# A change to a kernel

A Trainium2 kernel in raw Bass. Each change is traced through the code before it is run; then its result is given, and at the end why.

## The inputs

From the reference program:

~~~python
kernel_name = 'mk_conv_seq_d2_conv_nchw128_r2_251faa'
~~~

The reference program's inputs, by name, type and shape:

~~~text
x: float32 [8, 64, 64, 64]
L0_conv_k_td: float32 [9, 64, 64]
L0_conv_k_dt: float32 [9, 64, 64]
L0_conv_k_lr: float32 [9, 64, 64]
L0_conv_k_rl: float32 [9, 64, 64]
L1_conv_w_fc1: float32 [16, 64]
L1_conv_ln1_w: float32 [16]
L1_conv_ln1_b: float32 [16]
L1_conv_w_fc2: float32 [1600, 16]
L1_conv_ln2_w: float32 [64]
L1_conv_ln2_b: float32 [64]
L1_conv_w_expand: float32 [256, 64]
L1_conv_w_shrink: float32 [64, 256]
L1_conv_grn_gamma: float32 [256]
L1_conv_grn_beta: float32 [256]
~~~

## The kernel

This version passes the check below. Parts that the changes do not touch are left out, as marked.

~~~python
import math
from contextlib import ExitStack
import concourse.bass as bass
from concourse import mybir
F32 = mybir.dt.float32
F32R = mybir.dt.float32r
BF16 = mybir.dt.bfloat16
ALU = mybir.AluOpType
ACT = mybir.ActivationFunctionType
AX = mybir.AxisListType
P = 128
B, C, H, W = 8, 64, 64, 64
TAPS = 9
REACH = 2
OFFSETS = 2 * REACH + 1
WP, HP = W // 2, H // 2
PADDED = WP + 2 * REACH
LINE = B * WP
UNROLL = 12
ROWS_A_LOAD = 4
# ... lines 21 to 26 left out
CR, CE = C // 4, 4 * C
HALVES = CE // P
# ... lines 29 to 31 left out
UNITS = 2 * B
ROWS = HP // 2
UCOLS = ROWS * W
CROWS = ROWS // 2
COLS = CROWS * W
SUBS = 2
STAT_COLS = UCOLS // 4 // SUBS
XW, XJ = W + K - 1, HP + 2
PE_TAPS = [(1, s) for s in range(K)]
DVE_TAPS = [("cross", 0), ("cross", 1), ("cross", 3), ("cross", 4), ("up", 0), ("up", 4), ("down", 0), ("down", 4),
# ... lines 42 to 44 left out
ACT_TAPS = [MIDDLE + SIDES, MIDDLE[::-1] + SIDES]
def build(nc, x, k_td, k_dt, k_lr, k_rl, fc1, ln1_w, ln1_b, fc2, ln2_w, ln2_b,
          expand, shrink, gamma, beta, out):
    with ExitStack() as ctx:
        ctx.enter_context(nc.allow_non_contiguous_dma(reason="small parameters and rows of images"))
        psum = ctx.enter_context(nc.psum_tensor("psum", [P, 8, 512], F32))
        bank = [psum[:, i, :] for i in range(8)]
        def sb(name, shape, dt=F32):
            return ctx.enter_context(nc.sbuf_tensor(name, shape, dt))
        kept = dict(
            x=sb("x", [P, B, HP, W]),
            ident=sb("ident", [P, P]),
            ident_half=sb("ident_half", [P, C]),
            centre=sb("centre", [P, 2, C]),
# ... lines 59 to 65 left out
            expand_t=sb("expand_t", [P, HALVES, P]),
            shrink_t=sb("shrink_t", [P, HALVES, C]),
            ln2=sb("ln2", [P, 2]),
            gamma=sb("gamma", [P, HALVES]),
            beta=sb("beta", [P, HALVES]),
# ... lines 71 to 74 left out
def scans(nc, bank, kept, x, kernels, fc1, ln1_w, ln1_b, fc2, ln2_w, ln2_b,
          expand, shrink, gamma, beta):
    ident = kept["ident"]
# ... lines 78 to 80 left out
    with ExitStack() as ctx:
        def sb(name, shape, dt=F32):
            return ctx.enter_context(nc.sbuf_tensor(name, shape, dt))
# ... lines 84 to 97 left out
        ln2 = kept["ln2"]
# ... lines 99 to 123 left out
        def line(s, r):
            image = by_w if s < 2 else by_h
# ... lines 126 to 147 left out
        def _(sp):
# ... lines 149 to 174 left out
            for h in range(2):
                sp.dma_start(fc2_in[C * h:C * h + C, :],
                             fc2.rearrange("(c t) r -> c (t r)", t=K * K)).then_inc(params, 16)
                sp.dma_start(expand_in[:, :, h, :],
                             expand.rearrange("(m o) c -> o m c", m=HALVES)).then_inc(params, 16)
# ... lines 180 to 184 left out
            sp.dma_start(kept["gamma"][:, :], gamma.rearrange("(m o) -> o m", m=HALVES)).then_inc(params, 16)
            sp.dma_start(kept["beta"][:, :], beta.rearrange("(m o) -> o m", m=HALVES)).then_inc(params, 16)
            for i, v in enumerate((ln1_w, ln1_b)):
                sp.dma_start(kept["ln1_wb"][:, i, :],
                             v.rearrange("(a r) -> a r", a=1).to_broadcast([B, CR])).then_inc(params, 16)
# ... lines 190 to 193 left out
        def _(pool):
            pool.memset(ident[:, :], 0.0).then_inc(ident_zero, 1)
# ... lines 196 to 200 left out
            pool.memset(kept["centre"][:, :, :], 0.0).then_inc(consts, 1)
# ... lines 202 to 204 left out
            pool.affine_select(out=own, in_=own, compare_op=ALU.is_ge, fill=0.0, base=0,
                               pattern=[[-CR, T_GROUP]], channel_multiplier=1).then_inc(mask_step, 1)
            pool.wait_ge(mask_step, 2)
            pool.affine_select(out=own, in_=own, compare_op=ALU.is_ge, fill=0.0, base=CR - 1,
                               pattern=[[CR, T_GROUP]], channel_multiplier=-1).then_inc(mask_step, 1)
# ... lines 210 to 216 left out
            def add_line(n, last_line):
                pool.wait_ge(line_done, n)
                pool.wait_ge(summed, n - first[3])
                pool.tensor_tensor(line_sum, line_sum, last_line, ALU.add).then_inc(summed, 1)
# ... lines 221 to 228 left out
            pool.tensor_copy(line_sum, line(3, W - 1)).then_inc(summed, 1)
# ... lines 230 to 232 left out
        def _(act):
            def spread(i, n, part):
                g, p, v = part // 2, part % 2, n % STAGES
                load = STAGES * i + n
                rows = (by_w[:, :, ROWS_A_LOAD * load:ROWS_A_LOAD * (load + 1), :] if isinstance(i, int) else
# ... lines 238 to 245 left out
            def turn(r, j, hp, count):
                if count is not None:
                    act.wait_ge(line_done, count)
                for p in range(2):
# ... lines 250 to 254 left out
                    src = (by_w[C * p:C * p + C, :, r, :] if isinstance(r, int) else
                           by_w[C * p:C * p + C, :, bass.ds(r, 1), :].rearrange("c b a i -> c b (a i)"))
                    act.activation(dst, src, ACT.Copy).then_inc(turned, 1)
# ... lines 258 to 287 left out
            act.activation(kept["expand_t"][:, :, :],
                           prep_ps[0][:, 0:HALVES * P].rearrange("p (m o) -> p m o", m=HALVES), ACT.Copy)
            n = T_GROUPS - 1
            act.activation(kept["fc2_t"][:, 0:n, :], prep_ps[2][:, 0:n * P].rearrange("k (g c) -> k g c", c=P), ACT.Copy)
            act.activation(kept["fc2_t"][0:CR, n, :], prep_ps[2][0:CR, n * P:(n + 1) * P], ACT.Copy)
            act.wait_ge(line_done, first[3])
            act.activation(kept_line(3, W - 1), line(3, W - 1), ACT.Copy)
        @block.vector
        def _(dve):
# ... lines 297 to 303 left out
            def split_low(s):
                dve.tensor_tensor(taps_lo[:, s, :, :], taps[:, s, :, :, :].rearrange("p d o c -> p d (o c)"),
                                  taps_hi[:, s, :, :].bitcast(F32), ALU.subtract).then_inc(taps_ready, 1)
            def split_later(s):
                dve.wait_ge(later_high, s)
                split_low(s)
# ... lines 310 to 313 left out
            split_low(0)
            def prepare_constants():
                dve.wait_ge(consts, 1)
                dve.memset(kept["pick"][0:C, SUBS - 1:SUBS], 1.0 / C)
                dve.memset(kept["pick"][C:P, 2 * SUBS - 1:2 * SUBS], 1.0 / C)
                dve.wait_ge(ident_ready, 1)
                dve.tensor_tensor(kept["ident_half"][:, :], ident[:, 0:C], ident[:, C:P], ALU.add)
                dve.wait_ge(params, 16 * N_PARAMS)
                for hp in range(2):
                    half = slice(C * hp, C * hp + C)
                    dve.tensor_scalar(kept["centre"][half, hp, :], ident[half, half], 1.0 / C, ln2[half, 0:1],
                                      ALU.subtract, ALU.mult)
            part = slice(REACH, REACH + WP)
            as_lines = lambda t: t.rearrange("p (b i) -> p b i", b=B)
            def keep_line(s, k, slot):
                made = (slot + 1) % SLOTS
                dve.wait_ge(low_ready, first[s] + k + 1)
                dve.tensor_tensor(kept_line(s, row_of(s, k)), line_hi[:, made, :, part].bitcast(F32),
                                  line_lo[:, made, :, part].bitcast(F32), ALU.add).then_inc(line_done, 1)
            def high(s, k, slot):
# ... lines 334 to 339 left out
                dve.scalar_tensor_tensor(out=line_hi[:, (slot + 1) % SLOTS, :, part],
                                         in0=as_lines(line_ps[slot][:, 0:LINE]), scalar=0.0,
                                         in1=x_line, op0=ALU.max, op1=ALU.add).then_inc(high_ready, 1)
            def low(s, k, slot):
# ... lines 344 to 346 left out
                dve.scalar_tensor_tensor(out=line_lo[:, (slot + 1) % SLOTS, :, part],
                                         in0=as_lines(line_ps[slot][:, 0:LINE]), scalar=0.0,
                                         in1=as_lines(rest[:, slot % 2, :]), op0=ALU.max,
                                         op1=ALU.add).then_inc(low_ready, 1)
# ... lines 351 to 380 left out
        def _(pe):
            def main_product(s, k, slot):
# ... lines 383 to 385 left out
                for d in range(OFFSETS):
                    mm = pe.matmul(line_ps[slot][:, 0:LINE], taps_hi[:, s, d, :],
                                   line_hi[:, slot, :, d:d + WP], start=(d == 0), stop=(d == OFFSETS - 1))
                mm.then_inc(main_done, 1)
            def low_products(s, k, slot):
# ... lines 391 to 397 left out
                for d in range(OFFSETS):
                    mm = pe.matmul(line_ps[slot][:, 0:LINE], taps_hi[:, s, d, :],
                                   line_lo[:, slot, :, d:d + WP], start=False, stop=(d == OFFSETS - 1),
                                   skip_group_check=True)
                mm.then_inc(low_done, 1)
# ... lines 403 to 414 left out
            def prepare():
                pe.wait_ge(params, 16 * N_PARAMS)
                pe.wait_ge(ident_ready, 1)
                for m in range(HALVES):
                    pe.transpose(prep_ps[0][:, m * P:(m + 1) * P],
                                 expand_in[:, m, :, :].rearrange("o a c -> o (a c)"), ident[:, :])
                for m in range(HALVES):
                    pe.transpose(prep_ps[1][:, m * C:(m + 1) * C], shrink_in[:, m * P:(m + 1) * P], ident[0:C, 0:C])
                pe.transpose(prep_ps[1][:, HALVES * C:HALVES * C + CR], fc1_in[:, :, :].rearrange("r a c -> r (a c)"),
                             ident[0:CR, 0:CR])
                for g in range(T_GROUPS):
                    n = min(P, K * K * CR - g * P)
                    mm = pe.transpose(prep_ps[2][0:n, g * P:(g + 1) * P], fc2_in[:, g * P:g * P + n], ident[:, :])
                mm.then_inc(prep_mm, 1)
# ... lines 429 to 439 left out
def block_two(nc, psum, kept, out):
    x = kept["x"]
    conv_ps, exp_ps, out_ps, stat_ps = psum[:, 0:4, :], psum[:, 4:6, :], psum[:, 6, :], psum[:, 7, :]
    acc = conv_ps.rearrange("p (u c) (j w) -> p u (c j) w", u=2, w=W)
    with ExitStack() as ctx:
        def sb(name, shape, dt=F32):
            return ctx.enter_context(nc.sbuf_tensor(name, shape, dt))
        def sem(name):
            return ctx.enter_context(nc.semaphore(name))
        N_DVE, N_ACT = len(DVE_TAPS) + 1, len(ACT_TAPS[0])
        PART_STEPS = N_ACT - 1
        VAR_STEPS = 2
        WIDE = 3
        INNERS = 2
        EXP_SETS = 2
        LAST = UNITS - 1
        FREE_CONV = 4 * (LAST - 1)
        RESP_STEPS = 5
        x_hi = sb("x_hi", [P, 2, ROWS, XW], F32R)
        x_lo = sb("x_lo", [P, 2, ROWS, XW], F32R)
        dyn_hi = sb("dyn_hi", [P, 2, len(PE_TAPS), 2, C], F32R)
# ... lines 461 to 468 stand in the diff
        var = sb("var", [P, STAT_COLS])
        std = sb("std", [P, STAT_COLS])
        rstd = sb("rstd", [P, 2, STAT_COLS])
        rstd_wide = sb("rstd_wide", [P, UCOLS])
# ... lines 473 to 479 stand in the diff
        expand_bias = sb("expand_bias", [P, HALVES])
        out_bias = sb("out_bias", [P, 1])
        eps_col = sb("eps_col", [P, 1])
        pooled = sb("pooled", [P, B])
        hid = sb("hid", [B, 3, CR])
        hid_each = squares[0:B, 0:T_GROUP * CR].rearrange("b (t r) -> b t r", t=T_GROUP)
        hid_stat = sb("hid_stat", [B, 4])
        hid_own = squares[:, 256:256 + T_GROUP * B].rearrange("p (t b) -> p t b", t=T_GROUP)
# ... lines 488 to 492 left out
        rstd_dram = nc.dram_tensor("rstd_dram", [2, P, STAT_COLS], F32, kind="Internal").ap()
        pads = sem("pads")
        weights_mm = sem("weights_mm")
# ... lines 496 to 498 left out
        hid_var = sem("hid_var")
        hid_sd = sem("hid_sd")
# ... lines 501 to 510 left out
        conv_done = sem("conv_done")
        tap_step = sem("tap_step")
        prod_ready = sem("prod_ready")
        part_step = sem("part_step")
# ... lines 515 to 522 left out
        spread_made = sem("spread_made")
        wide_done = sem("wide_done")
        normed_ready = sem("normed_ready")
        exp_done = sem("exp_done")
        gelu_done = sem("gelu_done")
        energy_ready = sem("energy_ready")
        energy_summed = sem("energy_summed")
# ... lines 530 to 535 left out
        SLOTS_RUN = range(-1, UNITS)
        def place(u, kind, col):
            b, h = u // 2, u % 2
            dw = col - 2
            w0, w1 = max(0, -dw), min(W, W - dw)
            j0, j1 = ROWS * h, ROWS * (h + 1)
            if kind == "up":
                lo = max(j0, 1)
                return (x[:, b, lo - 1:j1 - 1, w0 + dw:w1 + dw], slice(lo - j0, ROWS), slice(w0, w1),
                        tap_all[:, col, b:b + 1])
            if kind == "down":
                hi = min(j1, HP - 1)
                return (x[:, b, j0 + 1:hi + 1, w0 + dw:w1 + dw], slice(0, hi - j0), slice(w0, w1),
                        tap_all[:, (K - 1) * K + col, b:b + 1])
            return crossed[:, h, :, w0 + dw:w1 + dw], slice(0, ROWS), slice(w0, w1), tap_cross[:, col, b:b + 1]
        def exp_set(e):
            first = 4 if e < FREE_CONV else (4, 0)[(e - FREE_CONV) % EXP_SETS]
            return psum[:, first:first + 2, :]
        def out_bank(k):
            if k < 2 * (LAST - 3):
                return out_ps
# ... lines 557 to 562 stand in the diff
        @block.sync
        def _(sp):
            o = out.rearrange("b c (j p) w -> b p c j w", p=2)
            def cross(u):
                b, h = u // 2, u % 2
                if u >= 2:
                    sp.wait_ge(tap_step, N_DVE * (u - 1))
                lo, hi = max(ROWS * h - 1, 0), min(ROWS * (h + 1) + 1, HP)
                sp.dma_start(crossed[0:C, h, ROWS - (ROWS * (h + 1) - 1 - lo):ROWS, :],
                             x[C:P, b, lo:ROWS * (h + 1) - 1, :]).then_inc(crossed_loaded[h], 16)
                sp.dma_start(crossed[C:P, h, 0:hi - ROWS * h - 1, :],
                             x[0:C, b, ROWS * h + 1:hi, :]).then_inc(crossed_loaded[h], 16)
            def store(u):
                b, j = u // 2, ROWS * (u % 2)
                sp.wait_ge(finished, 2 * (u + 1))
                for p in range(2):
                    sp.dma_start(o[b, p][:, j:j + ROWS, :], x[C * p:C * p + C, b, j:j + ROWS, :]).then_inc(stored, 16)
            def store_chunk(u, c):
                b, j = u // 2, ROWS * (u % 2) + CROWS * c
                sp.wait_ge(finished, 2 * u + c + 1)
                for p in range(2):
                    sp.dma_start(o[b, p][:, j:j + CROWS, :], x[C * p:C * p + C, b, j:j + CROWS, :]).then_inc(stored, 16)
            def spread_rstd(u):
# ... lines 586 to 592 left out
                rows = rstd_dram[u % 2].rearrange("(g q) n -> g (q n)", g=4)
                for h in range(2):
                    mine = rows[:, SUBS * h * STAT_COLS:SUBS * (h + 1) * STAT_COLS].rearrange("(a g) n -> a g n", a=1)
                    sp.dma_start(rstd_wide[C * h:C * h + C, :].rearrange("p (g n) -> p g n", g=4),
                                 mine.to_broadcast([C, 4, SUBS * STAT_COLS])).then_inc(rstd_spread, 16)
            cross(0)
            for s in SLOTS_RUN:
                if s - 1 in range(UNITS):
# ... lines 601 to 603 left out
                if s + 2 < UNITS:
# ... lines 605 to 607 left out
            for u in range(LAST - 1, UNITS):
                for c in range(2):
                    store_chunk(u, c)
            sp.wait_ge(stored, 32 * (UNITS + 2))
        @block.gpsimd
        def _(pool):
            for t in (x_hi, x_lo):
                for w in (0, W + 2):
                    pool.memset(t[:, :, :, w:w + 2].bitcast(F32), 0.0)
            pool.memset(eps_col[:, :], EPS).then_inc(pads, 1)
            def split_high(u):
                pool.wait_ge(conv_done, 2 * (u - 1))
                pool.tensor_copy(x_hi[:, u % 2, :, 2:2 + W],
                                 x[:, u // 2, ROWS * (u % 2):ROWS * (u % 2 + 1), :]).then_inc(xhi_ready, 1)
            def split_low(u):
                pool.wait_ge(xhi_ready, u + 1)
                pool.tensor_tensor(x_lo[:, u % 2, :, 2:2 + W], x[:, u // 2, ROWS * (u % 2):ROWS * (u % 2 + 1), :],
                                   x_hi[:, u % 2, :, 2:2 + W].bitcast(F32), ALU.subtract).then_inc(xlo_ready, 1)
            def add_part(u, rows, cols, other):
                dst = part[:, u % 2, rows, cols]
# ... lines 628 to 634 stand in the diff
            def make_dyn(b):
                shape = [P, 2 * len(PE_TAPS), C]
                diagonal = kept["ident_half"][:, :].rearrange("p (a c) -> p a c", a=1).to_broadcast(shape)
                if b >= 2:
                    pool.wait_ge(conv_done, 4 * (b - 1))
                for t, full in ((tap_hi, dyn_hi), (tap_lo, dyn_lo)):
                    t = t[:, b, :, :].bitcast(F32).rearrange("p t (o a) -> p (t o) a", a=1).to_broadcast(shape)
                    last = pool.tensor_tensor(full[:, b % 2, :, :, :].rearrange("p t o c -> p (t o) c"),
                                              diagonal, t, ALU.mult)
                last.then_inc(dyn_ready, 1)
            def norm(u):
                pool.wait_ge(rstd_spread, 32 * (u + 1))
                if u > 0:
                    pool.wait_ge(exp_done, 4 * u)
                image = inner[:, u % INNERS, :, :].rearrange("p j w -> p (j w)")
                pool.tensor_tensor(normed[:, :], image, rstd_wide[:, :], ALU.mult).then_inc(normed_ready, 1)
# ... lines 651 to 657 stand in the diff
                                     row.to_broadcast([P, 4, 2, C])).then_inc(spread_made, 1)
            for s in range(UNITS):
                e = s - 2
                if e >= 0:
                    norm(e)
                for n in range(1, N_ACT):
                    add_product(s, n)
                if s + 2 < UNITS:
                    split_high(s + 2)
                    split_low(s + 2)
# ... lines 668 to 672 left out
        def _(act):
            def split_high(u):
                act.activation(x_hi[:, u % 2, :, 2:2 + W], x[:, u // 2, ROWS * (u % 2):ROWS * (u % 2 + 1), :],
                               ACT.Copy).then_inc(xhi_ready, 1)
            def product(u, n):
                src, rows, cols, weight = place(u, *ACT_TAPS[u % 2][n])
                if n == 0:
                    if u > 1:
                        act.wait_ge(tap_step, N_DVE * (u - 1))
                    dst = part[:, u % 2, rows, cols]
                else:
                    if u >= 1:
                        act.wait_ge(part_step, PART_STEPS * (u - 1) + n)
                    dst = prod[:, n - 1, rows, cols]
                act.activation(dst, src, ACT.Copy, scale=weight).then_inc(prod_ready, 1)
            def square(u):
                act.wait_ge(tap_step, N_DVE * (u + 1))
                if u > 0:
                    act.wait_ge(stats_done, u)
                act.activation(squares[:, :], inner[:, u % INNERS, :, :].rearrange("p j w -> p (j w)"),
                               ACT.Square).then_inc(squared, 1)
            def square_mean(u):
                act.wait_ge(stats_done, u + 1)
                act.activation(mean_sq[:, :], stat_ps[:, 0:STAT_COLS], ACT.Square).then_inc(mean_squared, 1)
            def root(u):
# ... lines 698 to 700 left out
                act.activation(std[:, :], var[:, :], ACT.Sqrt, bias=eps_col[:, :]).then_inc(std_ready, 1)
            def root_energy(b):
                act.wait_ge(energy_summed, b + 1)
                if b > 0:
                    act.wait_ge(resp_step, RESP_STEPS * b)
# ... lines 706 to 714 stand in the diff
                act.wait_ge(gelu_done, 4 * u + 2 * (m + 1))
                if h == 0 and b > 0:
                    act.wait_ge(energy_summed, b)
# ... lines 718 to 735 stand in the diff
                if n in range(UNITS):
                    add_squares(n, 1)
                if w in range(UNITS):
                    square(w)
                if s + 1 < UNITS:
                    product(s + 1, 0)
                if w in range(UNITS):
                    square_mean(w)
                    root(w)
                if n in range(UNITS) and n % 2 == 1:
                    root_energy(n // 2)
                for i, between in enumerate(((1, 2), (), (3, 4), ())):
                    if e in range(UNITS):
                        gelu(e, i // 2, i % 2)
                    if i == 1 and e in range(UNITS):
                        add_squares(e, 0)
# ... lines 752 to 762 stand in the diff
                    add_squares(LAST - 1, 0)
            for i in range(4):
                gelu(LAST, i // 2, i % 2)
            root_energy(B - 1)
        @block.vector
        def _(dve):
            n_chain = [0]
            def link(ins):
                n_chain[0] += 1
                ins.then_inc(chain, 1)
                dve.wait_ge(chain, n_chain[0])
            def split_low(u):
                dve.wait_ge(xhi_ready, u + 1)
                dve.tensor_tensor(x_lo[:, u, :, 2:2 + W], x[:, 0, ROWS * u:ROWS * (u + 1), :],
                                  x_hi[:, u, :, 2:2 + W].bitcast(F32), ALU.subtract).then_inc(xlo_first, 1)
            def make_dyn():
                shape = [P, 2 * len(PE_TAPS), C]
                diagonal = kept["ident_half"][:, :].rearrange("p (a c) -> p a c", a=1).to_broadcast(shape)
                for t, full, ready in ((tap_hi, dyn_hi, dyn_first), (tap_lo, dyn_lo, dyn_ready)):
                    t = t[:, 0, :, :].bitcast(F32).rearrange("p t (o a) -> p (t o) a", a=1).to_broadcast(shape)
                    dve.tensor_tensor(full[:, 0, :, :, :].rearrange("p t o c -> p (t o) c"),
                                      diagonal, t, ALU.mult).then_inc(ready, 1)
            def add_part(u):
                dve.wait_ge(part_step, PART_STEPS * (u + 1))
                dve.wait_ge(tap_step, N_DVE * u + N_DVE - 1)
                if u >= INNERS:
                    dve.wait_ge(normed_ready, u - INNERS + 1)
                dve.scalar_tensor_tensor(out=inner[:, u % INNERS, :, :], in0=part[:, u % 2, :, :], scalar=1.0,
# ... lines 791 to 815 stand in the diff
                    dve.wait_ge(std_ready, u)
                squares_mean = stat_ps[:, STAT_COLS:2 * STAT_COLS]
                dve.tensor_tensor(var[:, :], squares_mean, mean_sq[:, :], ALU.subtract).then_inc(var_step, 1)
                dve.wait_ge(var_step, VAR_STEPS * u + 1)
                dve.scalar_tensor_tensor(out=var[:, :], in0=var[:, :], scalar=0.0, in1=squares_mean, op0=ALU.max,
                                         op1=ALU.min).then_inc(var_step, 1)
            def make_rstd(u):
                dve.wait_ge(std_ready, u + 1)
                if u > 1:
                    dve.wait_ge(rstd_stored[u % 2], 16 * (u // 2))
# ... lines 826 to 844 stand in the diff
                dve.wait_ge(resp_mean, b + 1)
                dve.tensor_scalar(resp[:, 2, 0:1], resp_col(b), EPS, None, ALU.add).then_inc(resp_step, 1)
                dve.wait_ge(resp_step, n + 1)
                dve.reciprocal(resp[:, 3, 0:1], resp[:, 2, 0:1]).then_inc(resp_step, 1)
                dve.wait_ge(resp_step, n + 2)
                gamma, factor = (gamma_ps, factor_ps) if b < B - 1 else (kept["gamma"][:, :], resp[:, 5, :])
                dve.scalar_tensor_tensor(out=resp[:, 4, :], in0=resp[:, 1, :], scalar=resp[:, 3, 0:1],
                                         in1=gamma, op0=ALU.mult, op1=ALU.mult).then_inc(resp_step, 1)
                dve.wait_ge(resp_step, n + 3)
                dve.tensor_scalar(factor, resp[:, 4, :], 1.0, None, ALU.add).then_inc(resp_step, 1)
                dve.wait_ge(resp_step, n + 4)
                shape = [P, HALVES, C]
                dve.tensor_tensor(shrink_now[:, :, :], kept["shrink_t"][:, :, :],
                                  factor.rearrange("p (m a) -> p m a", a=1).to_broadcast(shape),
                                  ALU.mult).then_inc(resp_step, 1)
            def finish(u, c):
                k = 2 * u + c
                b, j = u // 2, ROWS * (u % 2) + CROWS * c
                dve.wait_ge(out_done, k + 1)
# ... lines 864 to 869 stand in the diff
            link(dve.memset(crossed[C:P, 1, ROWS - 1, :], 0.0))
            dve.wait_ge(pool_mm, 1)
            link(dve.tensor_reduce(hid_stat[:, 0:1], out_ps[0:B, 0:CR], AX.X, ALU.add))
            link(dve.tensor_scalar(hid_stat[:, 0:1], hid_stat[:, 0:1], 1.0 / CR, None, ALU.mult))
# ... lines 874 to 880 stand in the diff
                                          in1=kept["ln1_wb"][:, 0, :], op0=ALU.mult, op1=ALU.mult))
            shape = [B, T_GROUP, CR]
            dve.tensor_tensor(hid_each[:, :, :], hid[:, 2:3, :].to_broadcast(shape),
                              kept["ln1_wb"][:, 1:2, :].to_broadcast(shape), ALU.add).then_inc(hid_ready, 1)
            dve.wait_ge(pool_mm, 2)
            shape = [P, T_GROUP, B]
            dve.tensor_tensor(hid_own[:, :, :],
# ... lines 888 to 893 stand in the diff
            for pi in range(2):
                half = slice(C * pi, C * pi + C)
                for po in range(2):
                    row = pi - po + 2
                    last = dve.tensor_copy(tap[half, :, :, po].rearrange("p b s -> p s b"),
                                           tap_all[half, row * K:(row + 1) * K, :])
            link(last)
            link(dve.tensor_copy(tap_hi[:, :, :, :], tap[:, :, :, :]))
            link(dve.tensor_tensor(tap_lo[:, :, :, :], tap[:, :, :, :], tap_hi[:, :, :, :].bitcast(F32), ALU.subtract))
            make_dyn()
# ... lines 904 to 910 stand in the diff
                def take(n):
                    if s in range(UNITS):
                        for i in range(taken[0], min(taken[0] + n, N_DVE)):
# ... lines 914 to 916 left out
                if v >= 0:
                    finish(v, 0)
                take(2)
                if n in range(UNITS) and n % 2 == 1:
                    sum_energy(n // 2)
                if w in range(UNITS):
                    make_var(w)
                take(1)
                if w in range(UNITS):
                    make_rstd(w)
                take(1)
                if v >= 0:
                    finish(v, 1)
                take(1)
# ... lines 931 to 970 stand in the diff
                      kept["ident"][0:B, 0:B], start=True, stop=True).then_inc(pool_mm, 1)
            pe.wait_ge(own_ready, 1)
            for g in range(T_GROUPS):
                n = min(T_GROUP, K * K - T_GROUP * g)
# ... lines 975 to 980 stand in the diff
                c, piece = divmod(piece, PIECES)
                if piece == 0 and c == 0:
                    if u >= 2:
                        pe.wait_ge(tap_step, N_DVE * (u - 1))
                        pe.wait_ge(xlo_ready, u - 1)
                    else:
                        pe.wait_ge(pads, 1)
# ... lines 988 to 992 left out
                products = [(n, part) for n in range(len(PE_TAPS)) for part in range(3)]
                per = len(products) // PIECES
                for n, part in products[per * piece:per * (piece + 1)]:
                    _, col = PE_TAPS[n]
                    if (u, c, n, part) == (0, 0, 0, 2):
                        pe.wait_ge(dyn_ready, 1)
                    weight, image = ((dyn_hi, x_hi), (dyn_hi, x_lo), (dyn_lo, x_hi))[part]
                    mm = pe.matmul(conv_ps[:, 2 * (u % 2) + c, :], weight[:, b % 2, n, :, :].rearrange("p o c -> p (o c)"),
                                   image[:, u % 2, CROWS * c:CROWS * (c + 1), col:col + W],
                                   start=((n, part) == products[0]), stop=((n, part) == products[-1]))
                if piece == PIECES - 1:
                    mm.then_inc(conv_done, 1)
            def statistics(u):
# ... lines 1006 to 1008 left out
                flat = inner[:, u % INNERS, :, :].rearrange("p j w -> p (j w)")
                for n, image in enumerate((flat, squares)):
                    for k in range(SUBS):
                        for g in range(4):
                            at = (g * SUBS + k) * STAT_COLS
                            mm = pe.matmul(stat_ps[32 * g:32 * g + 32, n * STAT_COLS:(n + 1) * STAT_COLS],
                                           kept["pick"][:, SUBS - 1 - k:SUBS - 1 - k + 32],
                                           image[:, at:at + STAT_COLS], start=(k == 0), stop=(k == SUBS - 1))
                mm.then_inc(stats_done, 1)
            def widen(c):
                if c == 0:
                    pe.wait_ge(rstd_ready, UNITS)
                    pe.wait_ge(spread_made, SUBS)
                    pe.wait_ge(tap_step, N_DVE * UNITS)
                for g in range(2):
                    for k in range(SUBS):
                        at = (g * SUBS + k) * STAT_COLS
                        mm = pe.matmul(psum[:, 2 + c, at:at + STAT_COLS], spread[:, 2 * c + g, k, :], rstd[:, LAST % 2, :],
                                       start=True, stop=True)
                mm.then_inc(wide_done, 1)
            def expand(u, m, c):
                e = 4 * u + 2 * m + c
                if e == 0:
                    pe.wait_ge(weights_ready, 1)
                if m == 0 and (c == 0 or u == LAST):
                    pe.wait_ge(normed_ready, u + 1 + c)
                if e == FREE_CONV + 1:
                    pe.wait_ge(tap_step, N_DVE * LAST)
                if 0 < e <= FREE_CONV:
                    pe.wait_ge(gelu_done, e)
                elif e >= FREE_CONV + EXP_SETS:
# ... lines 1040 to 1046 stand in the diff
                pe.wait_ge(resp_root, b + 1)
                if b > 0:
                    pe.wait_ge(resp_step, RESP_STEPS * b)
                for m in range(HALVES):
                    mm = pe.matmul(resp_col(b), kept["mean_ce"][:, :].to_broadcast([P, P]), resp[:, 1, m:m + 1],
                                   start=(m == 0), stop=(m == HALVES - 1))
                mm.then_inc(resp_mean, 1)
            def shrink(u, c):
# ... lines 1055 to 1058 left out
                elif k < 2 * (LAST - 3) + 1:
                    pe.wait_ge(finished, k)
                elif k < 4 * (B - 1):
                    pe.wait_ge(finished, k - 1)
# ... lines 1063 to 1069 stand in the diff
                u, w, e, n, v = s + 1, s - 1, s - 2, s - 3, s - 5
                def conv(piece):
                    if u < UNITS:
                        convolve(u, piece)
                def at_e(m, c):
                    if e in range(UNITS):
                        expand(e, m, c)
# ... lines 1077 to 1082 left out
                if w in range(UNITS):
# ... lines 1084 to 1089 left out
                if n in range(UNITS) and n % 2 == 1:
# ... lines 1091 to 1097 left out
            expand(LAST - 1, 0, 0)
            expand(LAST - 1, 0, 1)
            shrink(LAST - 4, 1)
            respond(B - 2)
# ... lines 1102 to 1113 stand in the diff
            for u in (LAST - 1, LAST):
                for c in range(2):
                    shrink(u, c)
_INS = ['x', 'L0_conv_k_td', 'L0_conv_k_dt', 'L0_conv_k_lr', 'L0_conv_k_rl', 'L1_conv_w_fc1', 'L1_conv_ln1_w',
# ... lines 1118 to 1136 left out
~~~

## The check

Each version is built for the chip and then run in the instruction-level simulator with its race detector on. The run must end, and the outputs must be finite and agree with the reference within bounds. A version can fail by a data race, a semaphore race, a deadlock, NaN or inf, wrong values, a read of memory that it has not written, or a refusal by the build. The simulator fills memory that was never written with NaN and refuses most reads of bytes that still belong to an earlier tile. The race detector takes semaphore waits and drains, with what follows from them, as order. Queue order serves between TensorE's matmuls and transposes, except in the row-tile case below; on another engine it does not order a compute instruction's write after an earlier compute instruction's read, whatever the distance. It also counts as data races, when nothing orders them, two engines on one PSUM bank and 32-partition quadrant, reads included; two matmuls from different row tiles of one tiling mode into one bank and quadrant; and two Pool instructions in which different Q7 cores both read or both write the same 16 partitions, the cores being counted from each operand's start partition. A wait on an engine's compute instruction covers its earlier compute instructions. Most reads of SBUF or PSUM bytes last written under another tensor's name are refused, padding included.

## Change 1, to the kernel above

~~~diff
--- before.py
+++ after.py
@@ -461,8 +461,9 @@
         dyn_lo = sb("dyn_lo", [P, 2, len(PE_TAPS), 2, C], F32R)
         crossed = sb("crossed", [P, 2, ROWS, W])
         prod = sb("prod", [P, PART_STEPS, ROWS, W])
-        spread = prod[:, 0, :, :].rearrange("p j w -> p (j w)").rearrange("p (g k c) -> p g k c", k=SUBS, c=P)
         part = sb("part", [P, 2, ROWS, W])
+        spread = part[:, 0, :, :].rearrange("p j w -> p (j w)").rearrange("p (g k c) -> p g k c", k=SUBS, c=P)
+        last_wide = prod[:, :, :, :].rearrange("p (m h) j w -> p m h (j w)", m=HALVES)
         inner = sb("inner", [P, INNERS, ROWS, W])
         squares = sb("squares", [P, UCOLS])
         mean_sq = sb("mean_sq", [P, STAT_COLS])
@@ -473,7 +474,7 @@
         normed = sb("normed", [P, UCOLS])
         dump = sb("dump", [P, 2 * UCOLS], BF16)
         wide = sb("wide", [P, HALVES, 2, WIDE, UCOLS])
-        energy = sb("energy", [P, HALVES, 2])
+        energy = sb("energy", [P, HALVES, 3])
         resp = sb("resp", [P, 6, HALVES])
         shrink_now = sb("shrink_now", [P, HALVES, C])
         expand_w = sb("expand_w", [P, HALVES, P])
@@ -557,6 +558,8 @@
             return psum[:, (6, 7, 6, 7, 4, 5, 0, 1)[k - 2 * (LAST - 3)], :]
         gamma_ps = stat_ps[:, 2 * STAT_COLS + 4:2 * STAT_COLS + 4 + HALVES]
         factor_ps = stat_ps[:, 2 * STAT_COLS + 8:2 * STAT_COLS + 8 + HALVES]
+        def grown(u):
+            return wide[:, :, :, u % WIDE, :] if u < LAST else last_wide
         def resp_col(b):
             return stat_ps[:, 2 * STAT_COLS:2 * STAT_COLS + 1] if b < B - 1 else psum[:, 3, 0:1]
         block = ctx.enter_context(nc.Block())
@@ -628,7 +631,7 @@
                 pool.tensor_tensor(dst, dst, other, ALU.add).then_inc(part_step, 1)
             def add_product(u, n):
                 _, rows, cols, _ = place(u, *ACT_TAPS[u % 2][n])
-                pool.wait_ge(prod_ready, N_ACT * (u + 1))
+                pool.wait_ge(prod_ready, N_ACT * u + n + 1)
                 if u + n > 1:
                     pool.wait_ge(part_step, PART_STEPS * u + n - 1)
                 add_part(u, rows, cols, prod[:, n - 1, rows, cols])
@@ -651,7 +654,7 @@
             pool.wait_ge(taps_known, 1)
             pool.wait_ge(dyn_ready, 1)
             def make_spread():
-                pool.wait_ge(part_step, PART_STEPS * UNITS)
+                pool.wait_ge(tap_step, N_DVE * LAST)
                 for k in range(SUBS):
                     row = kept["ident"][:, :].rearrange("p (g h k a) -> p g h k a", g=4, k=SUBS, a=1)[:, :, 0:2, k, :]
                     pool.tensor_copy(spread[:, :, k, :].rearrange("p g (h c) -> p g h c", c=C),
@@ -706,9 +709,9 @@
                 act.activation(resp[:, 1, :], resp[:, 0, :], ACT.Sqrt).then_inc(resp_root, 1)
             def gelu(u, m, c):
                 act.wait_ge(exp_done, 4 * u + 2 * m + c + 1)
-                if m == 0 and u >= WIDE:
+                if m == 0 and WIDE <= u < LAST:
                     act.wait_ge(out_done, 2 * (u - WIDE) + c + 1)
-                act.activation(wide[:, m, :, u % WIDE, c * COLS:(c + 1) * COLS], exp_set(4 * u + 2 * m + c),
+                act.activation(grown(u)[:, m, :, c * COLS:(c + 1) * COLS], exp_set(4 * u + 2 * m + c),
                                ACT.Gelu, bias=expand_bias[:, m:m + 1]).then_inc(gelu_done, 1)
             def add_squares(u, m):
                 b, h = u // 2, u % 2
@@ -718,18 +721,19 @@
                 if u + m > 0:
                     act.wait_ge(energy_ready, 2 * u + m)
                 act.activation(dump[:, :].rearrange("p (a n) -> p a n", a=2),
-                               wide[:, m, :, u % WIDE, :], ACT.Square,
+                               grown(u)[:, m, :, :], ACT.Square,
                                accum_out=energy[:, m, h:h + 1]).then_inc(energy_ready, 1)
+            act.activation(mean_sq[:, 0:1], kept["ident"][:, 0:1], ACT.Sqrt)
+            act.wait_ge(pads, 1)
+            act.wait_ge(hid_var, 1)
+            act.activation(hid_stat[:, 2:3], hid_stat[:, 1:2], ACT.Sqrt, bias=eps_col[0:B, :],
+                           scale=1.0 / CR).then_inc(hid_sd, 1)
             split_high(0)
             split_high(1)
-            act.wait_ge(pads, 1)
             act.wait_ge(weights_mm, 1)
             act.activation(expand_w[:, :, :], exp_ps[:, 0, 0:HALVES * P].rearrange("p (m o) -> p m o", m=HALVES), ACT.Copy)
             act.activation(expand_bias[:, :], exp_ps[:, 1, 0:HALVES], ACT.Copy)
             act.activation(out_bias[:, :], exp_ps[:, 1, HALVES:HALVES + 1], ACT.Copy).then_inc(weights_ready, 1)
-            act.wait_ge(hid_var, 1)
-            act.activation(hid_stat[:, 2:3], hid_stat[:, 1:2], ACT.Sqrt, bias=eps_col[0:B, :],
-                           scale=1.0 / CR).then_inc(hid_sd, 1)
             act.wait_ge(taps_known, 1)
             for s in SLOTS_RUN:
                 w, e, n = s - 1, s - 2, s - 3
@@ -752,11 +756,11 @@
                     for p in between:
                         if s + 1 < UNITS:
                             product(s + 1, p)
-            add_squares(LAST - 2, 1)
             square(LAST)
+            act.activation(hid_stat[:, 0:1], eps_col[0:B, :], ACT.Sqrt)
             square_mean(LAST)
+            root_energy(B - 2)
             root(LAST)
-            root_energy(B - 2)
             for i in range(4):
                 gelu(LAST - 1, i // 2, i % 2)
                 if i == 1:
@@ -791,25 +795,41 @@
                                          in1=acc[:, u % 2, :, :], op0=ALU.mult, op1=ALU.add).then_inc(tap_step, 1)
             def take_tap(u, i):
                 if i == N_DVE - 1:
-                    return add_part(u)
+                    return add_part(u) if u > 0 else add_first_part()
                 src, rows, cols, weight = place(u, *DVE_TAPS[i])
                 if i == 0:
-                    dve.wait_ge(conv_done, 2 * (u + 1))
+                    dve.wait_ge(conv_done, 1 if u == 0 else 2 * (u + 1))
                     dve.wait_ge(crossed_loaded[u % 2], 32 * (u // 2 + 1))
                 else:
                     dve.wait_ge(tap_step, N_DVE * u + i)
                 if u == 0:
-                    src, rows = src[:, CROWS - rows.start:rows.stop - rows.start, :], slice(CROWS, rows.stop)
+                    src, rows = src[:, 0:CROWS - rows.start, :], slice(rows.start, CROWS)
                 here = acc[:, u % 2, rows, cols]
                 dve.scalar_tensor_tensor(out=here, in0=src, scalar=weight, in1=here, op0=ALU.mult,
                                          op1=ALU.add).then_inc(tap_step, 1)
-            def first_chunk():
-                dve.wait_ge(conv_done, 1)
+            def second_chunk():
                 dve.wait_ge(crossed_loaded[0], 32)
-                for i in range(N_DVE - 1):
+                src, rows, cols, weight = place(0, *DVE_TAPS[-1])
+                first_acc = out_ps.rearrange("p (j w) -> p j w", w=W)
+                link(dve.tensor_scalar(first_acc[:, 0:rows.stop - CROWS, cols], src[:, CROWS - rows.start:rows.stop - rows.start, :],
+                                       weight, None, ALU.mult))
+                for i in range(N_DVE - 2):
                     src, rows, cols, weight = place(0, *DVE_TAPS[i])
-                    here = acc[:, 0, rows.start:CROWS, cols]
-                    link(dve.scalar_tensor_tensor(out=here, in0=src[:, 0:CROWS - rows.start, :], scalar=weight, in1=here, op0=ALU.mult, op1=ALU.add))
+                    here = first_acc[:, 0:rows.stop - CROWS, cols]
+                    ins = dve.scalar_tensor_tensor(out=here, in0=src[:, CROWS - rows.start:rows.stop - rows.start, :],
+                                                   scalar=weight, in1=here, op0=ALU.mult, op1=ALU.add)
+                    link(ins)
+            def add_first_part():
+                dve.wait_ge(part_step, PART_STEPS)
+                dve.wait_ge(conv_done, 2)
+                dve.wait_ge(tap_step, N_DVE - 1)
+                second = inner[:, 0, CROWS:ROWS, :]
+                link(dve.scalar_tensor_tensor(out=second, in0=part[:, 0, CROWS:ROWS, :], scalar=1.0,
+                                              in1=out_ps.rearrange("p (j w) -> p j w", w=W), op0=ALU.mult, op1=ALU.add))
+                link(dve.scalar_tensor_tensor(out=second, in0=second, scalar=1.0, in1=acc[:, 0, CROWS:ROWS, :],
+                                              op0=ALU.mult, op1=ALU.add))
+                dve.scalar_tensor_tensor(out=inner[:, 0, 0:CROWS, :], in0=part[:, 0, 0:CROWS, :], scalar=1.0,
+                                         in1=acc[:, 0, 0:CROWS, :], op0=ALU.mult, op1=ALU.add).then_inc(tap_step, 1)
             def make_var(u):
                 dve.wait_ge(mean_squared, u + 1)
                 if u > 0:
@@ -826,19 +846,24 @@
                 dve.reciprocal(rstd[:, u % 2, :], std[:, :]).then_inc(rstd_ready, 1)
             def norm(c):
                 dve.wait_ge(wide_done, c + 1)
-                dve.wait_ge(exp_done, 4 * LAST)
-                dve.tensor_tensor(normed[:, c * COLS:(c + 1) * COLS],
+                dve.tensor_tensor(squares[:, c * COLS:(c + 1) * COLS],
                                   inner[:, LAST % INNERS, c * CROWS:(c + 1) * CROWS, :].rearrange("p j w -> p (j w)"),
                                   psum[:, 2 + c, :], ALU.mult).then_inc(normed_ready, 1)
             def add_squares(u, m):
                 dve.wait_ge(gelu_done, 4 * u + 2 * (m + 1))
                 dve.wait_ge(energy_ready, 2 * u + m)
-                dve.wait_ge(energy_summed, B - 1)
-                grown = wide[:, m, :, u % WIDE, :]
-                dve.tensor_tensor_reduce(dump[:, :].rearrange("p (a n) -> p a n", a=2), grown, grown, 1.0, 0.0,
+                dve.wait_ge(energy_summed, u // 2)
+                image = grown(u)[:, m, :, :]
+                dve.tensor_tensor_reduce(dump[:, :].rearrange("p (a n) -> p a n", a=2), image, image, 1.0, 0.0,
                                          ALU.mult, ALU.add, energy[:, m, u % 2:u % 2 + 1]).then_inc(energy_ready, 1)
+            def add_squares_chunk(c):
+                dve.wait_ge(gelu_done, 4 * LAST + 3 + c)
+                dve.wait_ge(energy_ready, 2 * LAST + 1 + c)
+                image = grown(LAST)[:, 1, :, c * COLS:(c + 1) * COLS]
+                dve.tensor_tensor_reduce(dump[:, 0:2 * COLS].rearrange("p (a n) -> p a n", a=2), image, image, 1.0, 0.0,
+                                         ALU.mult, ALU.add, energy[:, 1, 1 + c:2 + c]).then_inc(energy_ready, 1)
             def sum_energy(b):
-                dve.wait_ge(energy_ready, 4 * (b + 1))
+                dve.wait_ge(energy_ready, 4 * (b + 1) + (b == B - 1))
                 dve.tensor_reduce(resp[:, 0, :], energy[:, :, :], AX.X, ALU.add).then_inc(energy_summed, 1)
             def respond(b):
                 n = RESP_STEPS * b
@@ -864,6 +889,7 @@
                 here = x[:, b, j:j + CROWS, :].rearrange("p j w -> p (j w)")
                 dve.scalar_tensor_tensor(out=here, in0=out_bank(k), scalar=out_bias[:, :], in1=here,
                                          op0=ALU.add, op1=ALU.add).then_inc(finished, 1)
+            dve.memset(energy[:, :, 2:3], 0.0)
             dve.tensor_reduce(pooled[:, :], kept["line_sum"][:, :, :], AX.X, ALU.add).then_inc(pooled_ready, 1)
             dve.memset(crossed[0:C, 0, 0, :], 0.0)
             dve.tensor_copy(gamma_ps, kept["gamma"][:, :])
@@ -874,7 +900,6 @@
             link(dve.tensor_scalar(hid[:, 0, :], out_ps[0:B, 0:CR], hid_stat[:, 0:1], None, ALU.subtract))
             dve.tensor_tensor_reduce(hid[:, 1, :], hid[:, 0, :], hid[:, 0, :], 1.0, 0.0, ALU.mult, ALU.add,
                                      hid_stat[:, 1:2]).then_inc(hid_var, 1)
-            split_low(0)
             dve.wait_ge(hid_sd, 1)
             link(dve.reciprocal(hid_stat[:, 3:4], hid_stat[:, 2:3]))
             link(dve.scalar_tensor_tensor(out=hid[:, 2, :], in0=hid[:, 0, :], scalar=hid_stat[:, 3:4],
@@ -888,6 +913,7 @@
                               out_ps[:, 2 * CR:2 * CR + B].rearrange("p (a b) -> p a b", a=1).to_broadcast(shape),
                               kept["own_t"][:, :].rearrange("p (t a) -> p t a", a=1).to_broadcast(shape),
                               ALU.mult).then_inc(own_ready, 1)
+            split_low(0)
             split_low(1)
             dve.wait_ge(pool_mm, 3)
             link(dve.tensor_copy(tap_all[:, :, :].rearrange("p t b -> p (t b)"), stat_ps[:, 0:K * K * B]))
@@ -904,7 +930,7 @@
             dve.tensor_copy(tap_cross[0:C, :, :], tap_all[0:C, K:2 * K, :])
             link(dve.tensor_copy(tap_cross[C:P, :, :], tap_all[C:P, 3 * K:4 * K, :]))
             dve.sem_inc(taps_known, 1)
-            first_chunk()
+            second_chunk()
             for s in SLOTS_RUN:
                 w, n, v = s - 1, s - 3, s - 5
                 taken = [0]
@@ -931,40 +957,41 @@
                 if n in range(UNITS) and n % 2 == 1:
                     respond(n // 2)
                 take(N_DVE)
-            finish(LAST - 4, 0)
+            add_squares(LAST - 2, 1)
             sum_energy(B - 2)
             make_var(LAST)
+            finish(LAST - 4, 0)
             make_rstd(LAST)
             finish(LAST - 4, 1)
             respond(B - 2)
             norm(0)
             norm(1)
+            add_squares(LAST - 1, 1)
             finish(LAST - 3, 0)
-            add_squares(LAST - 1, 1)
+            add_squares(LAST, 0)
+            add_squares_chunk(0)
+            add_squares_chunk(1)
+            sum_energy(B - 1)
             finish(LAST - 3, 1)
-            add_squares(LAST, 0)
-            finish(LAST - 2, 0)
-            add_squares(LAST, 1)
-            sum_energy(B - 1)
             respond(B - 1)
-            finish(LAST - 2, 1)
-            for u in (LAST - 1, LAST):
+            for u in (LAST - 2, LAST - 1, LAST):
                 for c in range(2):
                     finish(u, c)
         @block.tensor
         def _(pe):
             pe.wait_ge(pooled_ready, 1)
             pe.matmul(out_ps[0:B, 0:CR], pooled[:, :], kept["fc1_t"][:, :], start=True, stop=True).then_inc(pool_mm, 1)
-            for m in range(HALVES):
-                pe.matmul(exp_ps[:, 0, m * P:(m + 1) * P], kept["centre"][:, :, :].rearrange("p o c -> p (o c)"),
-                          kept["expand_t"][:, m, :], start=True, stop=True)
-            for m in range(HALVES):
-                pe.matmul(exp_ps[:, 1, m:m + 1], kept["expand_t"][0:C, m, :], kept["ln2"][0:C, 1:2], start=True, stop=True)
-            for hp in range(2):
+            def fold_weights():
                 for m in range(HALVES):
-                    mm = pe.matmul(exp_ps[C * hp:C * hp + C, 1, HALVES:HALVES + 1], kept["shrink_t"][:, m, :],
-                                   kept["beta"][:, m:m + 1], start=(m == 0), stop=(m == HALVES - 1))
-            mm.then_inc(weights_mm, 1)
+                    pe.matmul(exp_ps[:, 0, m * P:(m + 1) * P], kept["centre"][:, :, :].rearrange("p o c -> p (o c)"),
+                              kept["expand_t"][:, m, :], start=True, stop=True)
+                for m in range(HALVES):
+                    pe.matmul(exp_ps[:, 1, m:m + 1], kept["expand_t"][0:C, m, :], kept["ln2"][0:C, 1:2], start=True, stop=True)
+                for hp in range(2):
+                    for m in range(HALVES):
+                        mm = pe.matmul(exp_ps[C * hp:C * hp + C, 1, HALVES:HALVES + 1], kept["shrink_t"][:, m, :],
+                                       kept["beta"][:, m:m + 1], start=(m == 0), stop=(m == HALVES - 1))
+                mm.then_inc(weights_mm, 1)
             pe.wait_ge(hid_ready, 1)
             pe.matmul(out_ps[:, 2 * CR:2 * CR + B],
                       hid_each[:, :, :].rearrange("b t r -> b (t r)"),
@@ -975,6 +1002,7 @@
                 mm = pe.matmul(stat_ps[:, g * T_GROUP * B:(g * T_GROUP + n) * B], kept["fc2_t"][0:n * CR, g, :],
                                hid_own[0:n * CR, 0:n, :].rearrange("k t b -> k (t b)"), start=True, stop=True)
             mm.then_inc(pool_mm, 1)
+            fold_weights()
             PIECES = 3
             def convolve(u, piece):
                 b = u // 2
@@ -1040,7 +1068,8 @@
                     pe.wait_ge(gelu_done, e - EXP_SETS + 1)
                 for hp in range(2):
                     half = slice(C * hp, C * hp + C)
-                    mm = pe.matmul(exp_set(e)[:, hp, :], expand_w[half, m, :], normed[half, c * COLS:(c + 1) * COLS],
+                    image = normed if u < LAST else squares
+                    mm = pe.matmul(exp_set(e)[:, hp, :], expand_w[half, m, :], image[half, c * COLS:(c + 1) * COLS],
                                    start=True, stop=True)
                 mm.then_inc(exp_done, 1)
             def respond(b):
@@ -1063,7 +1092,7 @@
                 for m in range(HALVES):
                     for hp in range(2):
                         mm = pe.matmul(out_bank(k)[C * hp:C * hp + C, :], shrink_now[:, m, :],
-                                       wide[:, m, hp, u % WIDE, c * COLS:(c + 1) * COLS],
+                                       grown(u)[:, m, hp, c * COLS:(c + 1) * COLS],
                                        start=(m == 0), stop=(m == HALVES - 1))
                 mm.then_inc(out_done, 1)
             for s in SLOTS_RUN:
@@ -1102,12 +1131,13 @@
             widen(0)
             widen(1)
             expand(LAST - 1, 1, 0)
+            expand(LAST - 1, 1, 1)
+            expand(LAST, 0, 0)
+            expand(LAST, 0, 1)
             shrink(LAST - 3, 0)
-            expand(LAST - 1, 1, 1)
+            expand(LAST, 1, 0)
+            expand(LAST, 1, 1)
             shrink(LAST - 3, 1)
-            for m in range(HALVES):
-                for c in range(2):
-                    expand(LAST, m, c)
             shrink(LAST - 2, 0)
             shrink(LAST - 2, 1)
             respond(B - 1)
~~~

### Trace

1. The diff, in order.
- `spread` becomes a view of `part[:, 0]`; `last_wide` is a view of `prod`; `energy` gains a column; `grown(u)` selects `wide` or `last_wide`.
- Pool: `add_product` waits for `N_ACT*u+n+1`; `make_spread` waits for `tap_step`.
- Act: gelu(LAST) drops its `out_done` wait; the hidden-layer Sqrt moves to the front; two dummy Sqrts are added; the tail drops `add_squares(LAST-2,1)` and moves `root_energy(B-2)`.
- DVE: `second_chunk` uses bank 6; `add_first_part` is new; `norm` writes `squares` without its `exp_done` wait; squares are taken by chunk; the tail is reordered.
- PE: `fold_weights` runs later; expand(LAST) reads `squares`; the tail is reordered.

2. Are the views the right size? LAST=15 and UCOLS=1024. `spread` needs 4*2*128=1024, one slot of `part`. `last_wide` needs PART_STEPS=4; the `between` pairs (1,2),(3,4) plus product 0 give N_ACT=5, so 4 holds. Each view keeps its tensor's name. `energy` grows by 8 bytes a partition.

3. Does `make_spread` overwrite live `part[:,0]`? Its last user is unit 14, read by `add_part(14)`, which brings `tap_step` to N_DVE*15, exactly the awaited value. Unit 15 uses slot 1. The Act write and Pool adds of unit 14 precede that read through `part_step`.

4. Does gelu(15) write `prod` while Pool still adds from it? gelu(15,0,0) needs `exp_done` 61; expand(15,0,0) needs `normed_ready` 16; DVE norm(0) needs `wide_done`; widen waits `tap_step` N_DVE*16, after `part_step` 64. All `prod` reads are then complete.

5. `add_product(u,n)` reads `prod[n-1]`, made by product(u,n), which is increment 5u+n+1 of `prod_ready`. Trip u=0,n=1 waits 2; u=7,n=2 waits 38; u=15,n=4 waits 80. `part` comes from product 0, earlier on Act, and the `part_step` chain stays. Exact.

6. Start-up cycle? Act waits `pads` and `hid_var`, increments `hid_sd`, splits, then waits `weights_mm`. DVE reaches `hid_var` from PE's first matmul alone, then `hid_sd`, `hid_ready`, `own_ready`, and only then `split_low(0)` on `xhi_ready`. PE reaches `fold_weights` after `own_ready`. Nothing before `hid_sd` needs Act's later work, so no cycle exists. `eps_col` is covered by `pads`. The dummy `mean_sq` write reads `ident`, filled in the earlier block, and is covered by `hid_sd` before the taps and square_mean(0).

7. `second_chunk` on bank 6: earlier PE writes are covered by DVE's `pool_mm` waits, and DVE's own reads by later links. Row slices: up has rows 1..16, source 7:15, eight rows; cross and down use 8:16. Each link orders the accumulation. The first `tensor_scalar` must cover all 8x64 words, so `DVE_TAPS[-1]` must be a full-width tap. That entry is in omitted lines; its value is not guessed. The printed part of the list lacks ("cross",2), so nothing shown contradicts full coverage. The fp32 write to PSUM by VectorE is legal by the Trainium skill's page "PSUM — Partial Sum Buffer".

8. `take_tap(0,i)` now covers rows up to 8 in bank 0 after `conv_done` 1, which is c=0 because `divmod` runs c=0 first; PE is then on bank 1, a different bank. `add_first_part` waits `conv_done` 2 before bank 1, links its two steps that write `second`, and has one PSUM input per instruction. Its single `tap_step` increment makes N_DVE. shrink(0,0), the next PE user of bank 6, follows through statistics, norm, expand and gelu of unit 0.

9. `norm` lost `exp_done` 60. Could DVE's `normed_ready` increment precede Pool's norm(14)? PE passes expand(14,0,0), which waits `normed_ready` 15, before it issues widen, and DVE waits `wide_done`. So 16 cannot come early. The write to `squares` follows statistics(15): `rstd_ready` 16 descends from its results. expand(15) reads each half after 16 and 17.

10. Energy in the tail. DVE add_squares(13,1): gelu 56, `energy_ready` 27, `energy_summed` 6; it makes 28. sum_energy(6) waits 28 and makes 7. Act add_squares(14,0) waits 28 and 7, making 29; DVE (14,1) 30; (15,0) 31; the chunks wait 31 and 32 and make 33; sum_energy(7) waits 33. Chunks write `energy[:,1,1]` and `[:,1,2]`; column 2 was zeroed by DVE and covered by later links. `dump` follows the same chain. Every alternation of incrementing engine is separated by a wait.

11. `root_energy(6)` now precedes `root(15)`. Can PE respond(6) write bank 7 (`stat_ps`) while DVE make_var(15) reads it? `energy_summed` 7 comes before make_var, so that path gives no order. PE first runs shrink(11,1), k=23, and the branch `elif k < 2 * (LAST - 3) + 1: pe.wait_ge(finished, k)` waits for 23, namely finish(11,0). DVE now issues finish(11,0) after make_var(15), and a wait covers earlier DVE instructions. The preceding branch condition is omitted. Act's read in square_mean(15) is covered through `mean_squared`. Ordered.

12. Tail cycle check. make_var(15) needs square_mean(15), before root_energy(6) on Act; its statistics are in omitted PE lines ahead of `expand(LAST-1,0,0)`, since no printed tail line issues them. PE then goes expand(14), expand(15,0,*), needing gelu up to 60 and norm; shrink(12,0), k=24, needs DVE's respond(6), already past; expand(15,1,*) needs gelu 61 and 62. DVE's add_squares(14,1), finish(12,0), add_squares(15,0) and chunks each wait on PE or Act work already issuable. gelu(14) needs `out_done` 23 and 24, from shrink(11). shrink(13,0) waits finished 25 and shrink(13,1) 26, both before DVE's respond(7). No loop.

13. respond(7) rewrites `shrink_now`, read by shrink(13): PE issues shrink(13,0) and (13,1) before respond(7), whose `resp_mean` DVE awaits. PE's bank 3 write follows norm(1) through `resp_root`. finish(13) now comes later, with banks 6 and 7 untouched meanwhile; shrink(14) and (15) use 4, 5, 0 and 1, whose gelu reads precede `energy_summed` 8. The dummy `hid_stat[:,0:1]` write follows DVE's read through `hid_var`.

14. Weighing: no fault was found. The riskiest new access is PE respond(6) on bank 7 beside make_var(15), closed by shrink(11,1)'s `pe.wait_ge(finished, k)` with finish(11,0) moved behind make_var. The remaining doubt is the omitted last entry of `DVE_TAPS`. The forecast is a pass.

Verdict before the run: it passes the check (chance of passing: 87 in 100).

### Result

The version passed the check.

## Why change 1 passed

A near version failed with a data race:

~~~text
RaceCondition: Single-core race (core 0)
WRITE(part) without proper synchronization with prior op READ(part) which is DVE instruction #1084, but this WRITE is only synchronized with DVE instructions through #1072.
Prior Instruction I-5772 : DVE TensorScalarPtr wait:S[normed_ready]>=13 out=[dt.float32@inner_set:[[2048, 128], [1, 1024]]] in=[dt.float32@part_set:[[2048, 128], [1, 1024]], 1, dt.float32@psum_set:[[4096, 128], [1, 1024]]] op0=AluOpType.mult reverse0=False op1=AluOpType.add reverse1=False apply_transpose=False is_tensor_scalar_addr=False is_scalar_tensor_tensor=True is_tensor_tensor_scan=False negate_second_output=False  update:S[tap_step]++1
[cut]
~~~

From that version to this one:

~~~diff
--- before.py
+++ after.py
@@ -655,5 +655,5 @@
             pool.wait_ge(dyn_ready, 1)
             def make_spread():
-                pool.wait_ge(part_step, PART_STEPS * UNITS)
+                pool.wait_ge(tap_step, N_DVE * LAST)
                 for k in range(SUBS):
                     row = kept["ident"][:, :].rearrange("p (g h k a) -> p g h k a", g=4, k=SUBS, a=1)[:, :, 0:2, k, :]
~~~

The break that the near version shows is in the moved home of `spread`. It was a view of `prod[:, 0]`, read by Pool's adds, so waiting for all `part_step` increments was enough there. The diff makes it a view of `part[:, 0]`, whose last reader is DVE's `add_part(14)`. That reader increments `tap_step` to N_DVE*15, and `make_spread` now waits for it: `pool.wait_ge(tap_step, N_DVE * LAST)`. Unit 15 uses `part[:, 1]`, so no later unit touches slot 0; only `spread` itself does.

The near version differs only in that line. It kept `pool.wait_ge(part_step, PART_STEPS * UNITS)`, whose 64 increments come from Pool's own adds and tell nothing about DVE finishing its read. The message names WRITE(part) against READ(part) by I-5772, a DVE instruction waiting `normed_ready` >= 13, which is u - INNERS + 1 for u = 14, and updating `tap_step`. The write was ordered with DVE only through #1072, short of #1084. The writer is not named; the one-line difference makes it `make_spread`'s `tensor_copy`, which in the printed code is the only write of `part[:, 0]` after that read.

The deciding rule comes from the stated check: a write over bytes another engine reads needs order that covers that read, from semaphore waits and drains and what follows from them. On a chip, not run: the Trainium skill's architecture page says engines synchronize only through semaphores.

The trace in hindsight. The forecast was right. Step 3 decided it: the last reader of `part[:,0]` is unit 14, and `tap_step` N_DVE*15 is the awaited value; the near run confirms that this wait matters.



Step 14 named another place, bank 7 beside `make_var(15)`, as the riskiest; the near run shows the `spread` wait was at least as delicate. The result settles, for the check, the doubts resting on left-out lines: the last `DVE_TAPS` entry in step 7, the wait before shrink(0,0) in step 8, the earlier branch condition in step 11 and the statistics(15) position in step 12. Whether the chip agrees is not run.

To carry over. When a scratch view moves to another buffer, list the last readers of the new bytes by engine and check that the writer's waits cover each of those last readers, directly or through a chain of other engines' waits; a wait that fitted the old buffer may cover only other engines.
